# A change to a kernel

A Trainium2 kernel in raw Bass. Each change is traced through the code before it is run; then its result is given, and at the end why.

## The inputs

From the reference program:

~~~python
kernel_name = 'mk_vit_tower_d1_tok_img1024_r4_d0eb12'
~~~

The reference program's inputs, by name, type and shape:

~~~text
x: float32 [8, 3, 256, 256]
L0_tok_scharr: float32 [2, 1, 3, 3]
L0_attn_Wq: float32 [256, 256]
L0_attn_bq: float32 [256]
L0_attn_Wk: float32 [256, 256]
L0_attn_bk: float32 [256]
L0_attn_Wv: float32 [256, 256]
L0_attn_bv: float32 [256]
L0_attn_Wp: float32 [16, 16]
L0_ffn_ln_gamma: float32 [256]
L0_ffn_ln_beta: float32 [256]
L0_ffn_fc1_q: int32 [256, 1024]
L0_ffn_fc1_scales: float32 [2, 1024]
L0_ffn_fc1_bias: float32 [1024]
L0_ffn_fc2_q: int32 [1024, 256]
L0_ffn_fc2_scales: float32 [8, 256]
L0_ffn_fc2_bias: float32 [256]
~~~

## The kernel

This version passes the check below. Parts that the changes do not touch are left out, as marked.

~~~python
import concourse.bass as bass
from concourse import mybir
from contextlib import ExitStack
def vit_tower_kernel(nc, x, scharr, Wq, bq, Wk, bk, Wv, bv, Wp, ln_gamma, ln_beta,
                     fc1_q, fc1_scales, fc1_bias, fc2_q, fc2_scales, fc2_bias, out):
    fp32 = mybir.dt.float32
    fp32r = mybir.dt.float32r
    i32 = mybir.dt.int32
    ALU = mybir.AluOpType
    ACT = mybir.ActivationFunctionType
    AX = mybir.AxisListType
    P = 128
    B, C, N, E = x.shape
    NT = N // P
    KE = E // P
    D = Wp.shape[0]
    HEADS = E // D
    HPT = P // D
    F = fc1_q.shape[1]
    FT = F // P
    PAIRS = B // 2
    COLS = 2 * N
    EPS = 1e-5
    GRAY = (0.2989, 0.587, 0.114)
    Q_SCALE = float(D) ** -0.5
    SPLIT = 3 * D
    HALF = P // 2
    NCOL = HALF + SPLIT
    UNITS = HEADS // 2
    VW = D + 1
    OROWS = 32
    SLOTS = B * UNITS
    AHEAD = 10
    GROUPS = B * 4
    XBUF = 4
    PBUF = 11
    OBUF = 6
# ... lines 38 to 46 left out
    ident = at("ident", 16, [P, P], fp32)
# ... lines 48 to 72 left out
    negrow = at("negrow", 18.75, [NCOL, 2, N], fp32r)
    b2 = at("b2", 20.75, [P, E], fp32)
    att = at("att", 21.75, [P, 2, E], fp32)
    negmax = at("negmax", 23.75, [P, 2, UNITS, 2, NT], fp32)
    recip = at("recip", 24, [P, 2, HEADS], fp32)
    negsplit = at("negsplit", 24.125, [P, NT, NCOL], fp32)
    vals = at("vals", 25, [P, B, NT, HEADS * VW + 16], fp32)
# ... lines 80 to 84 left out
    halo = at("halo", 89.25, [96, B, E], fp32r)
# ... lines 86 to 97 left out
    qs = at("qs", 143, [P, 2, UNITS, COLS], fp32r)
    ks = at("ks", 175, [P, 2, UNITS, COLS], fp32r)
    halo_x = at("halo_x", 143, [32, B, E], fp32)
# ... lines 101 to 109 left out
    wp_rep = at("wp_rep", 172.5, [P, D], fp32)
    probs = at("probs", 43, [P, PBUF, NT * N], fp32)
    otr_b = at("otr_b", 65, [P, 2, N], fp32)
    otr_a = at("otr_a", 139, [P, 4, N], fp32)
# ... lines 114 to 131 left out
    def otr_of(G):
        r = G % OBUF
        return otr_a[:, r] if r < 4 else otr_b[:, r - 4]
    ctx = ExitStack()
    with ctx:
        def sem(name):
            return ctx.enter_context(nc.semaphore(name))
        bank = [ctx.enter_context(nc.psum_tensor(f"bank{r}", [P, COLS], fp32)) for r in range(8)]
        p2 = bank[3:7]
        av = bank[7]
# ... lines 142 to 181 left out
        s_store = [sem(f"qk_stored{i}") for i in range(4)]
        s_load = [[sem(f"qk_loaded{r}{m}") for m in range(KE)] for r in range(2)]
        s_ent = sem("ring_filled")
        s_done = sem("ring_freed")
        s_neg = sem("neg_rows_copied")
        s_split = sem("neg_max_split")
        s_p2 = sem("p2_scores")
# ... lines 189 to 194 stand in the diff
        s_w2s = sem("w2_scaled")
        s_w2r = sem("w2_ready")
        s_b2 = sem("b2_halved")
        s_bn = sem("statistics2")
        s_mv2 = sem("moments2")
        s_n3 = sem("n3_ready")
        s_nt = sem("nt_ready")
# ... lines 202 to 210 left out
        turns = []
        for p in range(-1, PAIRS):
            if p + 1 < PAIRS:
                turns.extend(("tok", p + 1, i) for i in range(2 if p >= 0 else 4))
            if p >= 0:
                if p + 1 < PAIRS:
                    turns.extend(("xt", p, kf) for kf in range(KE))
                    turns.extend(("tok", p + 1, i) for i in (2, 3))
                for i in range(6):
                    turns.append(("qkv", p, i))
                    if (p, i) == XT_LAST:
                        turns.extend(("xt", p + 1, kf) for kf in range(KE))
        turn = {key: n for n, key in enumerate(turns)}
        last_turns = [[key for key in turns if turn[key] % 4 == r][-1] for r in range(4)]
# ... lines 225 to 230 left out
            n = turn[key]
            if n >= 4:
                eng.wait_ge(s_free[n % 4], n // 4)
        def wait_read(eng, key):
            n = turn[key]
            eng.wait_ge(s_free[n % 4], n // 4 + 1)
        def filled(key):
# ... lines 238 to 265 stand in the diff
            if neg_after(s):
                entries.append(("neg",) + neg_after(s))
            if out_after(s):
                entries.append(("out",) + out_after(s))
            if s in N3_AT:
                entries.append(("n3",) + N3_AT[s])
        for p in range(1, PAIRS):
            entries.extend(("n3", p, kf) for kf in range(KE))
        entry = {key: n for n, key in enumerate(entries)}
        assert len(entry) == len(entries)
        drained = {key: n for n, key in enumerate(key for key in entries if key[0] != "neg")}
        ebank, before, held = {}, {}, {}
# ... lines 278 to 284 stand in the diff
            held[r] = key
        in_b = [[key for key in entries if ebank[key] == r and not (key[0] == "n3" and key[1] >= 1)][-1] for r in range(3)]
        def entry_bank(key):
            return bank[ebank[key]]
        def wait_entry(eng, key):
            eng.wait_ge(s_ent, entry[key] + 1)
        def wait_drained(eng, key):
            if key[0] == "neg":
# ... lines 293 to 302 stand in the diff
        block = ctx.enter_context(nc.Block())
        @block.sync
        def _(eng):
            def load_x(b):
                if b >= XBUF:
                    eng.wait_ge(s_gray, b - XBUF + 1)
                eng.dma_start(xr[:, b % XBUF], x[b].rearrange("c (t p) w -> p c t w", p=P)).then_inc(s_x[b % XBUF], 16)
            def store_qk(p, i):
                op, m = QKV[i]
                wait_read(eng, ("qkv", p, i))
                for part, src in enumerate((qk_h, qk_l)):
                    eng.dma_start(qk_dram[p, op, part, m * P:(m + 1) * P, :], src[:, i, :].bitcast(fp32)).then_inc(s_store[i], 16)
            def load_qk(p, m, k):
# ... lines 316 to 320 left out
                src = qk_dram[p, op, part, m * P:(m + 1) * P, :].rearrange("(u v d) t -> v d u t", v=2, d=D)[v]
# ... lines 322 to 325 left out
            def load_ffn(layer, part):
                q, sc, tiles = ((fc1_q, fc1_scales, KE), (fc2_q, fc2_scales, FT))[layer]
                lo, hi = (part % 2) * tiles // 2, (part % 2 + 1) * tiles // 2
                n = KE * F // tiles
                if part < 2:
                    src = q.rearrange("(k p) n -> p k n", p=P)[:, lo:hi]
                    eng.dma_start(wraw[:, lo * n:hi * n].rearrange("p (k n) -> p k n", k=hi - lo), src).then_inc(s_wraw, 16)
                else:
                    src = sc[lo:hi].rearrange("(a g) n -> a (g n)", a=1).broadcast_to([P, (hi - lo) * n])
                    eng.dma_start(wscale[:, lo * n:hi * n], src).then_inc(s_wraw, 16)
            eng.dma_start(s_all[:], scharr.rearrange("k o a b -> o (k a b)").broadcast_to([P, 18])).then_inc(s_scharr, 16)
# ... lines 337 to 340 left out
            eng.dma_start(wp_rep[:], Wp.unsqueeze(0).broadcast_to([HPT, D, D])).then_inc(s_wpd, 16)
# ... lines 342 to 346 left out
            for t in range(NT):
                eng.dma_start(bv2[:, t, :], bv.rearrange("(a n) -> a n", a=1).broadcast_to([P, E])).then_inc(s_wld, 16)
            for dst, src in ((gamma, ln_gamma), (beta, ln_beta), (b1col, fc1_bias)):
                eng.dma_start(dst[:], src.rearrange("(m p) -> p m", p=P), allow_slow_non_contiguous=True).then_inc(s_small, 16)
            eng.dma_start(b2[:], fc2_bias.rearrange("(a n) -> a n", a=1).broadcast_to([P, E])).then_inc(s_small, 16)
            for b in range(4, B):
# ... lines 353 to 363 left out
            eng.wait_ge(s_glp, B - 2)
# ... lines 365 to 376 left out
            wait_filled(eng, ("qkv", PAIRS - 1, 0))
            for i in range(2):
                eng.wait_ge(s_store[i], 32 * PAIRS)
            for part in range(4):
                load_ffn(0, part)
            for s in range(SLOTS):
                for p in (2, 3):
                    first = UNITS * (2 * p - 3) + 4
                    for m in range(KE):
                        k = s - first - 4 * m
                        if 0 <= k < 4:
                            if k == 0:
                                stored(p, m)
# ... lines 390 to 401 stand in the diff
                    eng.wait_ge(s_osb, 4 * p + j + 1)
                    eng.dma_start(out[2 * p + b, h * P:(h + 1) * P, :], osb[:, h, b * E:(b + 1) * E]).then_inc(s_out[h], 16)
            for r in range(2):
                eng.wait_ge(s_out[r], 32 * PAIRS)
        @block.gpsimd
        def _(eng):
            chain = [0]
            def link(ins):
                chain[0] += 1
                ins.then_inc(s_pl, 1)
                eng.wait_ge(s_pl, chain[0])
            eng.memset(ident[:], 0.0).then_inc(s_zero, 1)
# ... lines 414 to 418 left out
            eng.affine_select(out=ident[:], in_=ident[:], compare_op=ALU.not_equal, fill=1.0,
# ... lines 420 to 432 left out
            for dy in range(3):
                for dx in range(3):
                    w = s_all[:, 9 + 3 * dy + dx:9 + 3 * dy + dx + 1]
                    dst = bandp[:, dy - 1, dx] if dy else band1[:, dx]
                    ins = eng.tensor_scalar(dst, masks[:, dy], w, 0.5, ALU.mult, ALU.mult)
# ... lines 438 to 440 left out
            eng.memset(vals[:, :, :, 0:HEADS * VW].rearrange("p b t (h v) -> p (b t) h v", v=VW)[:, :, :, D:VW], 1.0).then_inc(s_zero, 1)
            eng.memset(vals[:].rearrange("p b t n -> p (b t) n")[:, :, HEADS * VW:], 0.0).then_inc(s_zero, 1)
            eng.wait_ge(s_wpd, 48)
            diag = wp_diag[:].rearrange("p (h e) -> p h e", e=D)
            link(eng.affine_select(out=diag, in_=wp_rep[:].unsqueeze(1).broadcast_to([P, HPT, D]), compare_op=ALU.is_ge, fill=0.0,
                                   base=0, pattern=[[-D, HPT], [0, D]], channel_multiplier=1))
            eng.affine_select(out=diag, in_=diag, compare_op=ALU.is_ge, fill=0.0,
                              base=D - 1, pattern=[[D, HPT], [0, D]], channel_multiplier=-1).then_inc(s_diag, 1)
            def gray_low(b):
                p = b // 2
                eng.wait_ge(s_grayh, b + 1)
                if p >= 2:
                    wait_filled(eng, ("tok", p - 2, 3))
                eng.tensor_tensor(gray_l[:, p % 2, :, b % 2, 1:E + 1], gray[:, b % 2],
                                  gray_h[:, p % 2, :, b % 2, 1:E + 1].bitcast(fp32), ALU.subtract).then_inc(s_glp, 1)
            def tok_rstd(p, t):
                js = slice(2 * t, 2 * t + 2)
                eng.wait_ge(s_mv, NT * p + t + 1)
                link(eng.tensor_scalar(vareps[:, js], mv[:, js, 1], EPS, 1.0, ALU.add, ALU.mult))
                eng.tensor_tensor(rstd[:, js], vareps[:, js], mhalf[:, js], ALU.pow).then_inc(s_rstd, 1)
            def split_max(b, half):
                u = 2 * b + half
                wait_drained(eng, ("head", UNITS * b + 4 * half + 3, 1))
                if u >= 1:
                    wait_entry(eng, ("neg", (u - 1) // 2, (u - 1) % 2))
                src = negmax[:, b % 2, half * 4:(half + 1) * 4].rearrange("p u v t -> p v t u")
                hi, lo = ([negsplit[:, :, HALF * v + 4 * part:HALF * v + 4 * part + 4] for v in range(2)] for part in range(2))
                for v in range(2):
                    ins = eng.tensor_scalar(hi[v].bitcast(fp32r), src[:, v], 1.0, 0.0, ALU.mult, ALU.add)
                link(ins)
                for v in range(2):
                    ins = eng.tensor_tensor(lo[v], src[:, v], hi[v], ALU.subtract)
# ... lines 473 to 479 stand in the diff
                var = mv[:, :, 1]
                if i == 0:
                    eng.wait_ge(s_mv2, p + 1)
                    link(eng.tensor_scalar(vareps[:], var, EPS, 1.0, ALU.add, ALU.mult))
                    link(eng.tensor_tensor(rstd[:], vareps[:], mhalf[:], ALU.pow))
                elif i == 1:
                    link(eng.tensor_tensor(share[:], rstd[:], rstd[:], ALU.mult))
                    link(eng.tensor_tensor(share[:], share[:], var, ALU.mult))
                    link(eng.tensor_scalar(share[:], share[:], EPS, 1.0, ALU.add, ALU.mult))
                elif i == 2:
                    link(eng.tensor_tensor(rstd2[:], share[:], mhalf[:], ALU.pow))
                elif i == 3:
                    eng.tensor_tensor(rboth[:], rstd[:], rstd2[:], ALU.mult)
                    eng.tensor_scalar(rplus[:, p], rstd[:], 1.0, 1.0, ALU.add, ALU.mult)
                    link(eng.tensor_scalar(nmean[:], mv[:, :, 0], -1.0, 0.0, ALU.mult, ALU.add))
                    link(eng.tensor_tensor(nshift[:, p], nmean[:], rstd[:], ALU.mult))
                else:
                    for j in (2 * i - 8, 2 * i - 7):
                        ins = eng.tensor_scalar(n3[p][:, j // 2, j % 2, :], hid[:, p, j // 2, j % 2, :], nmean[:, j:j + 1], rboth[:, j:j + 1],
                                                ALU.add, ALU.mult)
                    if i == 4:
                        link(ins)
                    else:
                        ins.then_inc(s_n3, 1)
                        eng.wait_ge(s_n3, p + 1)
            def residual(p, j):
                h = hid[:, p, j // 2, j % 2, :]
                link(eng.tensor_scalar(h, h, rplus[:, p, j:j + 1], nshift[:, p, j:j + 1], ALU.mult, ALU.add))
                eng.tensor_tensor(h, h, b2[:], ALU.add).then_inc(s_res, 1)
            def w1_step(i):
                k, i = i // 6, i % 6
                cols = slice(k * F, (k + 1) * F)
                full = w1full[:, cols]
                if i == 0:
# ... lines 514 to 517 left out
                    link(eng.tensor_scalar(full, wraw[:, cols], -128.0, 1.0, ALU.add, ALU.mult))
                elif i in (1, 2):
                    h = slice((i - 1) * F // 2, i * F // 2)
                    ins = eng.tensor_tensor(full[:, h], full[:, h], wscale[:, cols][:, h], ALU.mult)
# ... lines 522 to 526 left out
                elif i == 3:
                    link(eng.tensor_scalar(w1_h[:, k], full, 1.0, 0.0, ALU.mult, ALU.add))
                else:
                    h = slice((i - 4) * F // 2, (i - 3) * F // 2)
                    eng.tensor_tensor(w1_l[:, k, h], full[:, h], w1_h[:, k, h].bitcast(fp32), ALU.subtract).then_inc(s_w1r, 1)
            def w2_step(i):
                k, i = i // 6, i % 6
                cols = slice(k * F, (k + 1) * F)
                full = wraw[:, cols].bitcast(fp32)
                w2h, w2l = (w[:].rearrange("p f e -> p (f e)")[:, cols] for w in (w2_h, w2_l))
                if i == 0:
                    eng.wait_ge(s_wraw, 16 * 8)
                    link(eng.tensor_scalar(full, wraw[:, cols], -128.0, 0.5, ALU.add, ALU.mult))
                elif i in (1, 2):
                    h = slice((i - 1) * F // 2, i * F // 2)
                    link(eng.tensor_tensor(full[:, h], full[:, h], wscale[:, cols][:, h], ALU.mult))
                elif i == 3:
                    link(eng.tensor_scalar(w2h, full, 1.0, 0.0, ALU.mult, ALU.add))
                else:
                    h = slice((i - 4) * F // 2, (i - 3) * F // 2)
                    eng.tensor_tensor(w2l[:, h], full[:, h], w2h[:, h].bitcast(fp32), ALU.subtract).then_inc(s_w2r, 1)
# ... lines 548 to 553 left out
            gray_low(4)
            gray_low(5)
            tok_rstd(2, 0)
            tok_rstd(2, 1)
            gray_low(6)
            gray_low(7)
            tok_rstd(3, 0)
# ... lines 561 to 573 stand in the diff
                    eng.wait_ge(s_small, 16 * 4)
                    link(eng.tensor_scalar(b2[:], b2[:], 0.5, 0.0, ALU.mult, ALU.add))
                if s in spare:
# ... lines 577 to 588 stand in the diff
            for p in range(PAIRS):
                for j in range(4):
                    residual(p, j)
                if p + 2 < PAIRS:
                    for i in range(6):
                        normalise(p + 2, i)
        @block.vector
        def _(eng):
            chain = [0]
            def link(ins):
                chain[0] += 1
                ins.then_inc(s_dv, 1)
                eng.wait_ge(s_dv, chain[0])
# ... lines 602 to 609 left out
            for dy in range(3):
                for dx in range(3):
                    w = s_all[:, 3 * dy + dx:3 * dy + dx + 1]
                    if dy == 0:
                        ins = eng.tensor_scalar(band[:, dx], masks[:, dy], w, None, ALU.mult)
                    else:
                        ins = eng.scalar_tensor_tensor(out=band[:, dx], in0=masks[:, dy], scalar=w,
                                                       in1=band[:, dx], op0=ALU.mult, op1=ALU.add)
                link(ins)
            link(eng.tensor_scalar(band_h[:, 0], band[:], 0.5, None, ALU.mult))
            eng.scalar_tensor_tensor(out=band_l[:, 0].rearrange("p d j -> p (d j)"), in0=band[:].rearrange("p d j -> p (d j)"),
                                     scalar=0.5, in1=band_h[:, 0].rearrange("p d j -> p (d j)").bitcast(fp32),
                                     op0=ALU.mult, op1=ALU.subtract).then_inc(s_band, 1)
            def gray_add(b):
                g = gray[:, b % 2]
                eng.wait_ge(s_gray0, b + 1)
                link(eng.scalar_tensor_tensor(out=g, in0=xr[:, b % XBUF, 1], scalar=GRAY[1], in1=g, op0=ALU.mult, op1=ALU.add))
                eng.scalar_tensor_tensor(out=g, in0=xr[:, b % XBUF, 2], scalar=GRAY[2], in1=g, op0=ALU.mult, op1=ALU.add).then_inc(s_gray, 1)
# ... lines 628 to 636 left out
            for t in range(NT):
                dy = 2 if t == 0 else 0
                ins = eng.tensor_tensor(halo_p[:, t], halo_m[:, t].unsqueeze(1).broadcast_to([P, 2, 3]),
                                        s_all[:].rearrange("p (k a) -> p k a", k=2)[:, :, 3 * dy:3 * dy + 3], ALU.mult)
            link(ins)
            link(eng.tensor_reduce(halo_w[:], halo_p[:].rearrange("p t k x -> p (t k) x"), AX.X, ALU.add))
            link(eng.tensor_scalar(halo_wh[:], halo_w[:], 0.5, None, ALU.mult))
            link(eng.scalar_tensor_tensor(out=halo_wl[:], in0=halo_w[:], scalar=0.5, in1=halo_wh[:].bitcast(fp32),
                                          op0=ALU.mult, op1=ALU.subtract))
# ... lines 646 to 656 left out
            link(eng.tensor_reduce(picked[:], ident[:].rearrange("p (v c r u) -> p u v c r", v=2, c=8, r=2)[:, :, :, 0], AX.XY, ALU.add))
# ... lines 658 to 667 left out
            halo_low(slice(0, 2), 1)
            gray_add(2)
            gray_add(3)
            halo_low(slice(2, B), 2)
# ... lines 672 to 674 left out
            def weights(op):
# ... lines 676 to 678 left out
                cols = slice(op * E, (op + 1) * E)
                link(eng.tensor_scalar(wqk_h[:, :, cols], folded, scale, None, ALU.mult))
                eng.scalar_tensor_tensor(out=wqk_l[:, :, cols], in0=folded, scalar=scale, in1=wqk_h[:, :, cols].bitcast(fp32),
                                         op0=ALU.mult, op1=ALU.subtract).then_inc(s_wready, 1)
                eng.wait_ge(s_fold, 3)
                eng.tensor_scalar(qk_bias[:, op], bank[0][:, KE * op:KE * (op + 1)], scale, None, ALU.mult).then_inc(s_wready, 1)
            def edges(p, t):
                wait_read(eng, ("tok", p, 2 * t))
                wait_read(eng, ("tok", p, 2 * t + 1))
# ... lines 688 to 699 left out
            def tok_normalise(p, t):
# ... lines 701 to 703 left out
                for j in (2 * t, 2 * t + 1):
                    ins = eng.tensor_scalar(xn[:, j // 2, j % 2, :], hid[:, p, j // 2, j % 2, :], mv[:, j, 0:1], rstd[:, j:j + 1],
                                            ALU.subtract, ALU.mult)
# ... lines 707 to 712 left out
            def qkv_out(p, i):
                key = ("qkv", p, i)
                if QKV[i] is None:
                    b = 2 * p + i - 4
                    wait_filled(eng, key)
                    for t in range(NT):
                        dst = vals[:, b, t, 0:HEADS * VW].rearrange("p (h v) -> p h v", v=VW)[:, :, 0:D]
                        src = turn_bank(key)[:, t * E:(t + 1) * E].rearrange("p (h d) -> p h d", d=D)
                        ins = eng.tensor_tensor(dst, src, bv2[:, t].rearrange("p (h d) -> p h d", d=D), ALU.add)
# ... lines 722 to 729 left out
            def largest(k):
                b, u = k // UNITS, k % UNITS
                if b >= 2 and u % 4 == 0:
                    eng.wait_ge(s_split, 2 * (b - 2) + u // 4 + 1)
                for v in range(2):
                    key = ("head", k, v)
                    wait_entry(eng, key)
                    eng.tensor_reduce(negmax[:, b % 2, u, v], entry_bank(key)[:, :].rearrange("p (t k) -> p t k", t=NT),
                                      AX.X, ALU.max, negate=True).then_inc(s_done, 1)
            def scale_out(b, t):
                u = NT * b + t
                key = ("out", b, t)
                wait_entry(eng, key)
                v = entry_bank(key)[:, :].rearrange("p (h r) -> p h r", r=OROWS)
                link(eng.reciprocal(recip[:, t], v[:, :, D]))
                if u >= 2:
# ... lines 746 to 754 stand in the diff
                    eng.wait_ge(s_h2, 2 * NT * (p + 1))
                    if p >= 1:
                        eng.wait_ge(s_mv2, p)
                    eng.bn_stats(stats[:, j, :], hid[:, p, j // 2, j % 2, :]).then_inc(s_bn, 1)
                else:
                    eng.wait_ge(s_bn, 4 * (p + 1))
                    if p >= 1:
# ... lines 762 to 765 left out
            def nt_parts(p, kf):
# ... lines 767 to 777 left out
                eng.tensor_scalar(ntf[:, kf], entry_bank(key)[:, :], gamma[:, kf:kf + 1], beta[:, kf:kf + 1], ALU.mult, ALU.add).then_inc(s_done, 1)
# ... lines 779 to 797 left out
            tok_normalise(0, 1)
            for op in range(2):
                weights(op)
            for p in range(PAIRS):
                more = p + 1 < PAIRS
                if more:
                    edges(p + 1, 0)
# ... lines 805 to 815 stand in the diff
                    if i == 0 and p + 2 < PAIRS:
# ... lines 817 to 824 stand in the diff
            for s in range(END):
                if s + AHEAD < SLOTS:
# ... lines 827 to 832 stand in the diff
                    if first <= s < first + 5:
                        moments2(p, s - first)
                if s in N3_AT:
                    nt_parts(*N3_AT[s])
            for n in range(PAIRS * FT):
                y_low(n)
                for p in range(2, PAIRS):
# ... lines 840 to 849 left out
        def _(eng):
# ... lines 851 to 860 left out
            def gray_scale(b):
# ... lines 862 to 864 left out
                elif b >= 4:
                    eng.wait_ge(s_glp, b - 3)
                eng.activation(gray[:, b % 2], xr[:, b % XBUF, 0], ACT.Copy, scale=GRAY[0]).then_inc(s_gray0, 1)
            def gray_high(b):
                p = b // 2
                eng.wait_ge(s_gray, b + 1)
                if p >= 2:
                    wait_filled(eng, ("tok", p - 2, 3))
# ... lines 873 to 876 left out
            def edge(p, i):
                key = ("tok", p, i)
# ... lines 879 to 887 left out
            def xt_high(p, kf):
                key = ("xt", p, kf)
                wait_filled(eng, key)
                if p == PAIRS - 1:
                    wait_filled(eng, ("tok", p, 3))
                elif p >= 1:
                    wait_filled(eng, ("qkv", p - 1, 5))
                eng.activation(norms_of(p)[0][:, kf], turn_bank(key)[:, :], ACT.Copy).then_inc(s_hi, 1)
            def qk_high(p, i):
                op, m = QKV[i]
                key = ("qkv", p, i)
# ... lines 899 to 902 left out
            def exp_head(n):
                eng.wait_ge(s_p2, n // 2 + 1)
                if n == 0:
                    eng.wait_ge(s_gray, B)
                if n >= PBUF:
                    eng.wait_ge(s_av, (n - PBUF) // 4 + 1)
                eng.activation(probs[:, n % PBUF], p2[n % 4][:, :], ACT.Exp).then_inc(s_exp, 1)
            def neg_rows(b, half):
                key = ("neg", b, half)
                wait_entry(eng, key)
                if b >= 1:
                    eng.wait_ge(s_p2, UNITS * (b - 1) + 4 * (half + 1))
                eng.activation(negrow[:, half], entry_bank(key)[0:NCOL, 0:N], ACT.Copy).then_inc(s_neg, 1)
            def copy_av(G):
# ... lines 917 to 924 stand in the diff
                src = bank[F1_BANKS[n % 3]][:, :]
                eng.wait_ge(s_f1, n + 1)
                if p >= 2:
                    eng.wait_ge(s_f2, 4 * (p - 1))
                eng.activation(y_h[:, p % 2, f], src, ACT.Silu, bias=b1col[:, f:f + 1])
                if n >= 2:
                    eng.wait_ge(s_y, n - 1)
# ... lines 932 to 937 left out
            halo_high(slice(0, 2))
# ... lines 939 to 943 left out
            halo_high(slice(2, B))
# ... lines 945 to 950 left out
            for p in range(PAIRS):
# ... lines 952 to 957 left out
                if p + 2 < PAIRS:
                    gray_scale(2 * p + 4)
                if more:
                    edge(p + 1, 2)
                    edge(p + 1, 3)
                if p + 2 < PAIRS:
                    gray_high(2 * p + 4)
# ... lines 965 to 976 stand in the diff
                if s % 2 == 1 and 3 <= s < SLOTS - 1:
                    copy_av((s - 3) // 2)
                if neg_after(s):
                    neg_rows(*neg_after(s))
            eng.activation(unused[:], ident[:, 0:1], ACT.Silu)
            eng.wait_ge(s_small, 16 * 4)
            for n in range(PAIRS * FT):
                silu(n)
        @block.tensor
        def _(eng):
# ... lines 987 to 991 left out
            def tok(p, i):
                t, k = i // 2, i % 2
                key = ("tok", p, i)
                wait_freed(eng, key)
                if p == 0 and i == 1:
                    eng.wait_ge(s_band1, 1)
                if i == 0:
                    if p == 0:
                        eng.wait_ge(s_glv, 2)
                    else:
                        eng.wait_ge(s_glp, 2 * p)
                dst = turn_bank(key)[:, :].rearrange("p (b e) -> p b e", b=2)
                product(dst, [((band_h[:, k, dx], band_l[:, k, dx]),
                               (gray_h[:, p % 2, t, :, dx:dx + E], gray_l[:, p % 2, t, :, dx:dx + E])) for dx in range(3)], more_after=True)
                if p == 0 and i == 0:
                    eng.wait_ge(s_halo_b, 1)
                    eng.wait_ge(s_halo_l, 1)
                if p == 1 and i == 0:
                    eng.wait_ge(s_halo_l, 2)
                eng.matmul(dst, halo_b[:, t, k], halo[:, 2 * p:2 * p + 2, :], start=False, stop=True).then_inc(filled(key), 1)
            def keep_busy(n):
                for i in range(n):
                    eng.transpose(bank[7][:, 0:P], ident[:], ident[:])
            def xt(p, kf):
# ... lines 1016 to 1019 left out
                for b in range(2):
                    for t in range(NT):
                        c = (NT * b + t) * P
                        ins = eng.transpose(turn_bank(key)[:, c:c + P], xn[:, t, b, kf * P:(kf + 1) * P], ident[:])
                ins.then_inc(filled(key), 1)
            def qkv(p, i):
                key = ("qkv", p, i)
# ... lines 1027 to 1031 left out
                if QKV[i] is None:
# ... lines 1033 to 1039 left out
                    op, m = QKV[i]
                    c = op * E + m * P
                    ins = product(turn_bank(key)[:, :], [((wqk_h[:, kf, c:c + P], wqk_l[:, kf, c:c + P]), (xh[:, kf], xl[:, kf]))
                                                         for kf in range(KE)])
                ins.then_inc(filled(key), 1)
            def scores_by_query(k):
                b, u = k // UNITS, k % UNITS
# ... lines 1047 to 1054 stand in the diff
                        ins = eng.matmul(entry_bank(("head", k, v))[:, t * N:(t + 1) * N], qs[rows, r, u, c + t * P:c + (t + 1) * P],
                                         ks[rows, r, u, c:c + N], start=True, stop=True)
                        if t == NT - 1:
                            ins.then_inc(s_ent, 1)
            def scores_by_key(s):
                b, u = s // UNITS, s % UNITS
                r, c = (b // 2) % 2, (b % 2) * N
                n = 2 * s
                if s == 0:
                    eng.wait_ge(s_pick, 1)
                if u % 4 == 0:
                    wait_drained(eng, ("neg", b, u // 4))
                if s < 2:
                    for q in ((0,), (1, 2))[s]:
                        wait_read(eng, last_turns[q])
                if n >= 4:
                    eng.wait_ge(s_exp, n - 2)
                for v in range(2):
                    rows = slice(HALF * v, HALF * v + SPLIT)
                    eng.matmul(p2[(n + v) % 4][:, :].rearrange("p (t n) -> p t n", t=NT), pick[rows, u % 4:u % 4 + 1].broadcast_to([SPLIT, P]),
                               negrow[rows, u // 4].unsqueeze(1).broadcast_to([SPLIT, NT, N]), start=True, stop=False)
                for t in range(NT):
                    for v in range(2):
                        rows = slice(HALF * v, HALF * v + SPLIT)
                        ins = eng.matmul(p2[(n + v) % 4][:, t * N:(t + 1) * N], ks[rows, r, u, c + t * P:c + (t + 1) * P],
                                         qs[rows, r, u, c:c + N], start=False, stop=t == NT - 1)
                ins.then_inc(s_p2, 1)
# ... lines 1082 to 1088 stand in the diff
                        for i in (4, 5):
                            wait_read(eng, ("qkv", PAIRS - 1, i))
                    else:
                        eng.wait_ge(s_ot, G)
                for j in range(4):
                    h = 4 * g + j
                    ins = eng.matmul(av[OROWS * j:OROWS * (j + 1), 0:N], vals[:, b, t, h * VW:h * VW + OROWS],
                                     probs[:, (4 * G + j) % PBUF, t * N:(t + 1) * N], start=t == 0, stop=t == NT - 1)
                if t == NT - 1:
                    ins.then_inc(s_av, 1)
            def neg(b, half):
                key = ("neg", b, half)
                wait_room(eng, key)
                eng.wait_ge(s_split, 2 * b + half + 1)
# ... lines 1103 to 1108 stand in the diff
                eng.wait_ge(s_ot, 4 * (b + 1))
                for g in range(4):
                    ins = eng.transpose(entry_bank(key)[:, g * P:(g + 1) * P], otr_of(4 * b + g)[:, t * P:(t + 1) * P], ident[:])
                ins.then_inc(s_ent, 1)
            def n3_transposed(p, kf):
                key = ("n3", p, kf)
                wait_room(eng, key)
                eng.wait_ge(s_n3, p + 1)
                for j in range(4):
                    ins = eng.transpose(entry_bank(key)[:, j * P:(j + 1) * P], n3[p][:, j // 2, j % 2, kf * P:(kf + 1) * P], ident[:])
                ins.then_inc(s_ent, 1)
            def fc1(n, ks_=range(KE)):
                p, f = n // FT, n % FT
                r = F1_BANKS[n % 3]
                if ks_[0] == 0:
# ... lines 1124 to 1127 left out
                    elif n == 2:
                        eng.wait_ge(s_exp, 2 * SLOTS)
# ... lines 1130 to 1138 left out
            def fc2(p, f, js=range(4)):
                eng.wait_ge(s_y, FT * p + f + 1)
                if f == 0 and p == 0:
                    eng.wait_ge(s_w2r, 4)
                    eng.wait_ge(s_exp, B * HEADS)
                    eng.wait_ge(s_ot, GROUPS)
                for j in js:
                    if f == 0 and p >= 1:
                        eng.wait_ge(s_osb, 4 * (p - 1) + j + 1)
                    rows = slice(j * P, (j + 1) * P)
# ... lines 1149 to 1154 left out
            for op in range(2):
                for m in range(KE):
                    for kf in range(KE):
                        c = (m * KE + kf) * P
                        ins = eng.transpose(bank[op][:, c:c + P], wsrc[:, op, kf, m * P:(m + 1) * P], ident[:])
# ... lines 1160 to 1162 left out
            for i in range(4):
                tok(0, i)
# ... lines 1165 to 1167 left out
                for kf in range(KE):
                    for m in range(KE):
                        c = (m * KE + kf) * P
                        ins = eng.matmul(bank[2 + op][:, kf * E + m * P:kf * E + (m + 1) * P], wtr[:, op, c:c + P], wp_diag[:],
                                         start=True, stop=True)
                ins.then_inc(s_fold, 1)
            for op in range(2):
# ... lines 1175 to 1197 stand in the diff
            for s in range(END):
                if s % 2 == 0 and s + AHEAD < SLOTS:
                    scores_by_query(s + AHEAD)
                if s < SLOTS:
                    scores_by_key(s)
                if s % 2 == 1 and s + AHEAD < SLOTS:
                    scores_by_query(s + AHEAD)
# ... lines 1205 to 1210 stand in the diff
                if neg_after(s):
                    neg(*neg_after(s))
                if out_after(s):
                    out_rows(*out_after(s))
                if s in N3_AT:
                    n3_transposed(*N3_AT[s])
                if s in F1_AT:
# ... lines 1218 to 1233 left out
def kernel(**inputs):
# ... lines 1235 to 1240 left out
    for name in _INS:
        a = _np.ascontiguousarray(inputs[name])
        arrays[f"in_{name}"] = a
        args.append(nc.dram_tensor(f"in_{name}", a.shape, _mybir.dt.from_np(a.dtype), kind="ExternalInput").ap())
    args.append(nc.dram_tensor("out_0", (8, 256, 256), _mybir.dt.float32, kind="ExternalOutput").ap())
# ... lines 1246 to 1248 left out
~~~

## The check

Each version is built for the chip and then run in the instruction-level simulator with its race detector on. The run must end, and the outputs must be finite and agree with the reference within bounds. A version can fail by a data race, a semaphore race, a deadlock, NaN or inf, wrong values, a read of memory that it has not written, or a refusal by the build. The simulator fills memory that was never written with NaN and refuses most reads of bytes that still belong to an earlier tile.

## Change 1, to the kernel above

~~~diff
--- before.py
+++ after.py
@@ -189,6 +189,7 @@
         s_exp = sem("exps")
         s_av = sem("av_groups")
         s_ot = sem("av_copied")
+        s_half = sem("out_halves_scaled")
         s_h2 = sem("attention_added")
         s_w1f = sem("w1_full")
         s_w1r = sem("w1_ready")
@@ -238,28 +239,34 @@
             return s_fill[turn[key] % 4]
         def freed(key):
             return s_free[turn[key] % 4]
-        HEAD_AT = {(2, 0): 0, (2, 1): 1, (2, 2): 2, (2, 3): 3, (2, 4): 4, (2, 5): 5, (3, 0): 6, (3, 1): 7, (3, 3): 8, (3, 4): 9}
-        NEG_AT = {(3, 1): 0, (3, 3): 1}
+        HEAD_AT = {("tok", 3, 1): 0, ("tok", 3, 3): 1, ("qkv", 2, 0): 2, ("qkv", 2, 2): 3, ("qkv", 2, 3): 4, ("qkv", 2, 5): 5,
+                   ("qkv", 3, 0): 6, ("qkv", 3, 1): 7, ("qkv", 3, 3): 8, ("qkv", 3, 4): 9}
+        NEG_AT = {("qkv", 2, 5): 0, ("qkv", 3, 4): 1}
         def neg_after(s):
             b, i = s // UNITS, s % UNITS
             if i in (3, 7) and b + 1 < B:
                 return (b + 1, i // 4)
+        def half_at(s):
+            b, i = s // UNITS - 1, s % UNITS
+            if 0 <= b < B - 1 and i % 2 == 1:
+                return 4 * b + i // 2
+        def halves_before(s):
+            return sum(1 for q in range(s) if half_at(q) is not None)
         def out_after(s):
-            b, i = s // UNITS - 1, s % UNITS
-            if b >= 0 and i in ((3, 5) if b < B - 1 else (3, 4)):
-                return (b, i // 4 if b == B - 1 else (i - 3) // 2)
+            if s in (SLOTS + 3, SLOTS + 4):
+                return (B - 1, s - SLOTS - 3)
         END = SLOTS + 5
         N3_AT = {SLOTS - 9: (0, 0), SLOTS - 7: (0, 1)}
         F1_AT = {SLOTS + (-5, -3, -1, 0, 2, 3)[i]: (i // KE, i % KE) for i in range(6)}
         entries = []
         def head_entries(k):
             entries.extend(("head", k, v) for v in range(2))
-        for p in range(PAIRS):
-            for i in range(6):
-                if (p, i) in NEG_AT:
-                    entries.append(("neg", 0, NEG_AT[p, i]))
-                if (p, i) in HEAD_AT:
-                    head_entries(HEAD_AT[p, i])
+        for key in turns:
+            if key in NEG_AT:
+                entries.append(("neg", 0, NEG_AT[key]))
+            if key in HEAD_AT:
+                head_entries(HEAD_AT[key])
+        in_a = len(entries)
         for s in range(END):
             if s + AHEAD < SLOTS:
                 head_entries(s + AHEAD)
@@ -278,7 +285,7 @@
         wide = max(n for n, key in enumerate(entries) if key[0] == "head") + 1
         for n, key in enumerate(entries):
             if n < wide:
-                r = n % 3
+                r = n % 4 if n < in_a else n % 3
             else:
                 r = 1 if key == ("n3", 0, 1) else 0
             ebank[key], before[key] = r, held.get(r)
@@ -293,10 +300,13 @@
                 eng.wait_ge(s_neg, 2 * key[1] + key[2] + 1)
             else:
                 eng.wait_ge(s_done, drained[key] + 1)
-        def wait_room(eng, key):
-            if before[key]:
-                wait_drained(eng, before[key])
-        LN_AT = (SLOTS - 24, SLOTS - 10)
+        def wait_room(eng, *keys):
+            used = sorted((before[key] for key in keys if before[key]), key=lambda key: entry[key])
+            for kind in (True, False):
+                last = [key for key in used if (key[0] == "neg") == kind][-1:]
+                if last:
+                    wait_drained(eng, last[0])
+        LN_AT = (SLOTS - 32, SLOTS - 10)
         F1_BANKS = (2, 1, 3)
         N3_MADE = {FT * (p - 1) + kf: (p, kf) for p in range(1, PAIRS) for kf in range(KE)}
         N3_READ = {n + 2: key for n, key in N3_MADE.items()}
@@ -390,12 +400,12 @@
                             eng.wait_ge(s_p2, max(s, UNITS * (2 * p - 3) + 4 * (m + 1)))
                             for i in range(3 * k, 3 * k + 3):
                                 load_qk(p, m, i)
-                if s in (23, 24):
-                    if s == 23:
+                if s in (19, 20):
+                    if s == 19:
                         eng.wait_ge(s_w1f, 2)
                     eng.wait_ge(s_p2, s)
-                    load_ffn(1, 2 * s - 46)
-                    load_ffn(1, 2 * s - 45)
+                    load_ffn(1, 2 * s - 38)
+                    load_ffn(1, 2 * s - 37)
             for p in range(PAIRS):
                 for j in range(4):
                     h, b = j // 2, j % 2
@@ -473,7 +483,10 @@
                 ins.then_inc(s_split, 1)
             def add_attention(b, t):
                 u = NT * b + t
-                wait_drained(eng, ("out", b, t))
+                if b < B - 1:
+                    eng.wait_ge(s_half, 4 * b + 2 * t + 2)
+                else:
+                    wait_drained(eng, ("out", b, t))
                 h = hid[:, b // 2, t, b % 2, :]
                 eng.tensor_tensor(h, h, att[:, u % 2, :], ALU.add).then_inc(s_h2, 1)
             def normalise(p, i):
@@ -561,13 +574,15 @@
             tok_rstd(3, 1)
             split_max(0, 0)
             split_max(0, 1)
-            spare = [s for s in range(8, SLOTS - 8) if s % 8 in (0, 2, 3, 6, 7)]
+            spare = [s for s in range(6, SLOTS - 8) if s % 8 in (0, 2, 3, 4, 6, 7)]
             for s in range(END):
                 b = s // UNITS
                 if s % UNITS == 1 and b + 1 < B:
                     split_max(b + 1, 0)
                 if s % UNITS == 5 and b + 1 < B:
                     split_max(b + 1, 1)
+                if half_at(s) is not None and half_at(s) % 2 == 1:
+                    add_attention(b - 1, half_at(s) // 2 % 2)
                 if out_after(s):
                     add_attention(*out_after(s))
                 if s == 9:
@@ -577,12 +592,10 @@
                     n = spare.index(s)
                     if n < 12:
                         w1_step(n)
-                    elif n < 24:
-                        w2_step(n - 12)
-                    elif n < 29:
-                        normalise(0, n - 24)
-                        if n == 28:
-                            normalise(0, 5)
+                    elif 15 <= n < 27:
+                        w2_step(n - 15)
+                    elif 27 <= n < 33:
+                        normalise(0, n - 27)
                 if SLOTS - 5 <= s < SLOTS - 2:
                     for i in range(2):
                         normalise(1, 2 * (s - SLOTS + 5) + i)
@@ -746,9 +759,18 @@
                     eng.wait_ge(s_h2, u - 1)
                 eng.tensor_tensor(att[:, u % 2, :].rearrange("p (h d) -> p h d", d=D), v[:, :, 0:D],
                                   recip[:, t].unsqueeze(2).broadcast_to([P, HEADS, D]), ALU.mult).then_inc(s_done, 1)
+            def scale_half(s, n):
+                u, g = n // 2, n % 2
+                eng.wait_ge(s_ot, (s - 3) // 2 + 1)
+                v = av[:, N:].rearrange("p (h r) -> p h r", r=OROWS)
+                half = slice(g * UNITS, (g + 1) * UNITS)
+                link(eng.reciprocal(recip[:, u % 2, half], v[:, :, D]))
+                if u >= 2:
+                    eng.wait_ge(s_h2, u - 1)
+                eng.tensor_tensor(att[:, u % 2, :].rearrange("p (h d) -> p h d", d=D)[:, half], v[:, :, 0:D],
+                                  recip[:, u % 2, half].unsqueeze(2).broadcast_to([P, UNITS, D]), ALU.mult).then_inc(s_half, 1)
             def copy_av(G):
                 eng.wait_ge(s_av, G + 1)
-                wait_entry(eng, ("out", (G - OBUF) // 4, NT - 1))
                 eng.tensor_copy(otr_of(G), av[:, 0:N]).then_inc(s_ot, 1)
             def moments2(p, j):
                 if j < 4:
@@ -805,11 +827,17 @@
                 if more:
                     for kf in range(KE):
                         xt_low(p, kf)
+                    for i in range(2):
+                        if ("tok", p + 1, i) in HEAD_AT:
+                            largest(HEAD_AT["tok", p + 1, i])
                     tok_moments(p + 1, 0)
                     if p + 2 < PAIRS:
                         gray_add(2 * p + 4)
                     edges(p + 1, 1)
                     tok_moments(p + 1, 1)
+                    for i in (2, 3):
+                        if ("tok", p + 1, i) in HEAD_AT:
+                            largest(HEAD_AT["tok", p + 1, i])
                     tok_normalise(p + 1, 0)
                 for i in range(6):
                     qkv_out(p, i)
@@ -817,8 +845,8 @@
                         gray_add(2 * p + 5)
                     if i == 0 and more:
                         tok_normalise(p + 1, 1)
-                    if (p, i) in HEAD_AT:
-                        largest(HEAD_AT[p, i])
+                    if ("qkv", p, i) in HEAD_AT:
+                        largest(HEAD_AT["qkv", p, i])
                     if (p, i) == XT_LAST:
                         for kf in range(KE):
                             xt_low(p + 1, kf)
@@ -827,6 +855,8 @@
                     largest(s + AHEAD)
                 if s in (SLOTS - 1, SLOTS + 1):
                     copy_av((s - 3) // 2)
+                if half_at(s) is not None:
+                    scale_half(s, half_at(s))
                 if out_after(s):
                     scale_out(*out_after(s))
                 for p, first in enumerate(LN_AT):
@@ -917,8 +947,6 @@
                 eng.wait_ge(s_av, G + 1)
                 if G == 0:
                     wait_read(eng, ("qkv", PAIRS - 1, 5))
-                if G >= OBUF:
-                    wait_entry(eng, ("out", (G - OBUF) // 4, NT - 1))
                 eng.activation(otr_of(G), av[:, 0:N], ACT.Copy).then_inc(s_ot, 1)
             def silu(n):
                 p, f = n // FT, n % FT
@@ -965,12 +993,13 @@
                     gray_scale(2 * p + 5)
                 if p == 0:
                     eng.wait_ge(s_wready, 5)
+                if p == PAIRS - 1:
+                    neg_rows(0, 0)
                 for i in range(4):
                     qk_high(p, i)
                     if i == 1 and p + 2 < PAIRS:
                         gray_high(2 * p + 5)
-                    if (p, i) in NEG_AT:
-                        neg_rows(0, NEG_AT[p, i])
+            neg_rows(0, 1)
             for s in range(SLOTS):
                 exp_head(2 * s)
                 exp_head(2 * s + 1)
@@ -1047,8 +1076,7 @@
                 r, c = (b // 2) % 2, (b % 2) * N
                 if b % 2 == 0 and u % 4 == 0:
                     eng.wait_ge(s_load[r][u // 4], 16 * 12 * (b // 4 + 1))
-                for v in range(2):
-                    wait_room(eng, ("head", k, v))
+                wait_room(eng, ("head", k, 0), ("head", k, 1))
                 for t in range(NT):
                     for v in range(2):
                         rows = slice(HALF * v, HALF * v + SPLIT)
@@ -1082,7 +1110,11 @@
             def attend(G, t):
                 b, g = G // 4, G % 4
                 if t == 0:
-                    eng.wait_ge(s_exp, 4 * (G + 1))
+                    s = 2 * G + 3
+                    if s >= SLOTS:
+                        eng.wait_ge(s_exp, 4 * (G + 1))
+                    if halves_before(s) and half_at(s) is None:
+                        eng.wait_ge(s_half, halves_before(s))
                     if G == 0:
                         eng.wait_ge(s_zero, 4)
                         wait_read(eng, last_turns[3])
@@ -1103,6 +1135,13 @@
                 for t in range(NT):
                     ins = eng.transpose(entry_bank(key)[0:NCOL, t * P:(t + 1) * P], negsplit[:, t], ident[:])
                 ins.then_inc(s_ent, 1)
+            def out_half(s, n):
+                b, t, g = n // 4, n // 2 % 2, n % 2
+                eng.wait_ge(s_ot, (s - 3) // 2)
+                if n >= 1:
+                    eng.wait_ge(s_half, n)
+                for i in range(2):
+                    eng.transpose(av[:, N + i * P:N + (i + 1) * P], otr_of(4 * b + 2 * g + i)[:, t * P:(t + 1) * P], ident[:])
             def out_rows(b, t):
                 key = ("out", b, t)
                 wait_room(eng, key)
@@ -1175,23 +1214,27 @@
                 for m in range(KE):
                     ins = eng.matmul(bank[0][:, KE * op + m:KE * op + m + 1], wp_diag[:], qk_bcol[:, op, m:m + 1], start=True, stop=True)
             ins.then_inc(s_fold, 1)
+            def behind(*key):
+                if key in NEG_AT:
+                    neg(0, NEG_AT[key])
+                if key in HEAD_AT:
+                    scores_by_query(HEAD_AT[key])
             for p in range(PAIRS):
                 more = p + 1 < PAIRS
                 if more:
-                    tok(p + 1, 0)
-                    tok(p + 1, 1)
+                    for i in range(2):
+                        tok(p + 1, i)
+                        behind("tok", p + 1, i)
                     for kf in range(KE):
                         xt(p, kf)
-                    tok(p + 1, 2)
-                    tok(p + 1, 3)
+                    for i in (2, 3):
+                        tok(p + 1, i)
+                        behind("tok", p + 1, i)
                 if p == 0:
                     eng.wait_ge(s_wready, 5)
                 for i in range(6):
                     qkv(p, i)
-                    if (p, i) in NEG_AT:
-                        neg(0, NEG_AT[p, i])
-                    if (p, i) in HEAD_AT:
-                        scores_by_query(HEAD_AT[p, i])
+                    behind("qkv", p, i)
                     if (p, i) == XT_LAST:
                         for kf in range(KE):
                             xt(p + 1, kf)
@@ -1205,6 +1248,8 @@
                 if s == 1:
                     wait_read(eng, last_turns[3])
                     keep_busy(8)
+                if half_at(s) is not None:
+                    out_half(s, half_at(s))
                 if s % 2 == 1 and 0 <= s - 3 < 2 * GROUPS:
                     for t in range(NT):
                         attend((s - 3) // 2, t)
~~~

### Trace

1. Hunks in order.
- New semaphore `s_half`.
- `HEAD_AT`/`NEG_AT` re-keyed by turn; `half_at`, `halves_before` added; `out_after` only at s = 67, 68; `in_a` counts the early entries.
- Entry banks become `n % 4` for n < `in_a`: bank 3 joins the ring.
- `wait_room` takes several keys; `LN_AT` starts at 32.
- Second FFN load moves to s = 19, 20.
- `add_attention` waits `s_half` for b < 7.
- gpsimd schedule: `spare`, w2 and normalise positions.
- Vector: `scale_half` reads `av[:, N:]`, writes `recip`, `att`; both `copy_av` lose their `("out", ...)` waits.
- Vector, scalar and tensor follow the new keys; `neg_rows(0, 0)` comes before `qk_high(3, 0)`, `neg_rows(0, 1)` after `qk_high(3, 3)`.
- `attend` drops its `s_exp` wait for s < 64 and gains an `s_half` wait; `out_half` transposes into bank 7.

2. Sizes. E = N = 256 from the output shape and `entry_bank(...)` use, KE = 2, D = 16 (HEADS = 16, UNITS = 8), B = 8, PAIRS = 4, SLOTS = 64, GROUPS = 32. D agrees with `GROUPS = B * 4` times four heads each. `half_at(s)` runs n = 0 at s = 9, n = 1 at s = 11, n = 4 at s = 17, n = 27 at s = 63.

3. Are the removed `otr` waits covered? Group G overwrites the slot of G - 6. Slot of group 4b is last read by n%4 = 2, at s = 8b+13; its overwriter 4b+6 is attended at s = 8b+15. Groups 4b+2 and 4b+3 are last read at 8b+15 and overwritten by groups attended at 8b+19 and 8b+21. The copy waits `s_av` ≥ G+1, put on a matmul behind those transposes, and the Trainium skill's TensorE page says matmuls start and complete in program order. Covered.

4. Does `out_half` read finished copies? At s = 9 it waits `s_ot` ≥ 3 and reads groups 0, 1; at s = 11 it waits 4 and reads 2, 3; at s = 63 it waits 30 and reads groups 26, 27. All are copied by then.

5. Bank 7 is now shared by attend columns 0:256 and transposed columns 256:512, so any PE write against a vector read would collide. `scale_half(s)` waits `s_ot` ≥ (s-3)//2 + 1, so attend and its copy at s are finished. The next PE write, `out_half` at s+2, waits `s_half` ≥ n for its own n, meaning the previous half is done. At s = 65 there is no half, and `eng.wait_ge(s_half, halves_before(s))` waits 28. The bank is alternated correctly. The `start=t == 0` of attend clears bits in the bank, not data, per the PSUM page of the Trainium skill, so the transposes survive.

6. The dropped `s_exp` wait: attend(G) needs 4G+4 exps. At s = 2G+3, `scores_by_key(s)` earlier in the same iteration waits n - 2 = 2(2G+3) - 2 = 4G+4. Equal. G = 31 at s = 65 keeps its wait of 128.

7. `scale_half` data. Two groups of 4 heads × 32 columns give 8 heads; heads 8g+4i+j match `half`. `att[u % 2]` reuse waits `s_h2` ≥ u-1. `add_attention` waits 4b+2t+2: 2 for (0,0), 4 for (0,1), 28 for (6,1). The tensor_tensor takes one PSUM operand, legal. No fault.

8. Early ring. Phase A entries: head0 n 0,1; head1 2,3; head2 4,5; head3 6,7; head4 8,9; neg(0,0) 10; head5 11,12; head6 13,14; head7 15,16; head8 17,18; neg(0,1) 19; head9 20,21; `in_a` = 22. Bank 3 holds n = 3, 7, 11, 15, 19. So neg(0,1), 19 % 4 = 3, sits in bank 3, and `neg_rows(0, 1)` on scalar reads it.

9. Who else writes bank 3? `p2 = bank[3:7]`, so `p2[0]` is bank 3, and `scores_by_key(0)` with n = 0, v = 0 writes `p2[0]` with start=True. Which waits stand before it? The body is printed whole: `s_pick`; `wait_drained(eng, ("neg", b, u // 4))`, which for s = 0 is neg(0,0), `s_neg` ≥ 1; `wait_read(eng, last_turns[0])`; the `s_exp` wait applies only for n ≥ 4. Nothing names neg(0,1), which would need `s_neg` ≥ 2.

10. Is it closed indirectly? There are 48 turns and the last six are qkv(3,0..5), n 42 to 47, so `last_turns[0]` is qkv(3,2). Its reading precedes `neg_rows(0, 1)` in the scalar queue, which comes after all of `qk_high(3, 0..3)`. The PE also runs `scores_by_query(10)` first: entries 22 and 23 get banks 1 and 2, whose predecessors are n = 21 (head 9) and n = 18 (head 8), both drained through `s_done` by vector. `scores_by_query(9)` waits on n = 16, 17, heads too. Vector's `largest(9)` waits `s_ent`, raised by PE after neg(0,1) was written, not after scalar read it. `split_max(1, 0)` waits `wait_entry` on neg, again a PE increment. The exps stand behind `neg_rows` on scalar but s = 0 waits for none. The next wait on `s_neg` ≥ 2 is `wait_drained(("neg", 0, 1))` at s = 4, and s = 2 waits `s_exp` ≥ 2, both too late.

11. So the ACT copy of `entry_bank(key)[0:NCOL, 0:N]` in bank 3 and the first PE write of `p2[0]` are unordered: same bytes and a bank conflict. In time the copy may well finish first, but no semaphore says so. The old ring used banks 0 to 2 only, so `scores_by_key(0)` never needed such a wait.

12. Other bank 3 entries: n = 15 (head 7) is drained before neg(0,1) is written, by `wait_room`. Bank 3's fold use is finished by `s_wready` ≥ 5 before qkv(0,0), long before n = 3. Closed.

13. Cycles: `neg_rows(0, 0)` needs PE's neg after qkv(2,5), which needs `split_max(0, 0)`, which needs head 3, drained by vector after `qkv_out(2, 2)`. None of these needs qkv(3,0). Correction of step 2: D is inferred, but step 7 holds for it. The w2 steps begin at spare[15] = 26, after w1 ends at 20 and the loads of s = 19, 20. `normalise(0, 0)` is at 42, behind `moments2` from 32. The addresses of `n3` and the w2 tiles are left out, so their overlaps cannot be judged.

14. Weighing: the halves pipeline is sound and no deadlock shows. The one fault is the missing order between `neg_rows(0, 1)` and `scores_by_key(0)` on bank 3, present on every schedule as an absent happens-before edge. The forecast is that the race detector should report a data race there.

Verdict before the run: it fails with a data race (chance of passing: 10 in 100).

### Result

The version failed with a data race.

~~~text
PsumBankConflict: PSUM bank conflict (core 0): PE WRITE(bank3) and the earlier Activation READ(bank3) both use PSUM bank 3, partitions 0-31, and nothing orders them: the earlier instruction is Activation instruction #71 and engine PE is only synchronized with Activation instructions through #70.
Prior Instruction I-1984 : ACT Activation wait:S[ring_filled]>=20 out=[dt.float32r@negrow_76_set+256:[[512, 112], [1, 256]]] in=[dt.float32@bank3_set:[[512, 112], [1, 256]], 0, 1, 0] func=ActivationFunctionType.Copy  update:S[neg_rows_copied]++1
Current Instruction I-3151 :  PE Matmult wait:S[freed0]>=12 out=[dt.float32@bank3_set:[[512, 128], [1, 512]]] in=[dt.float32r@negrow_76_set:[[512, 48], [0, 2], [1, 256]], dt.float32r@pick_74_set:[[4, 48], [0, 128]]] start_tensor_calc=True stop_tensor_calc=False tile_size=(64, 128) tile_position=(0, 0) 
~~~

## Trying a fix

Steps 8 to 11 found this. `ring_filled>=20` is neg(0,1), entry 19, whose ACT copy reads bank3 as #71; the PE write waits only `freed0>=12`, turn 44. The first `p2[0]` write needs `s_neg` ≥ 2; waiting there keeps the four-bank early ring.

~~~diff
--- before.py
+++ after.py
@@ -1091,4 +1091,5 @@
                 if s == 0:
                     eng.wait_ge(s_pick, 1)
+                    wait_drained(eng, ("neg", 0, 1))
                 if u % 4 == 0:
                     wait_drained(eng, ("neg", b, u // 4))
~~~

`wait_drained` on neg(0,1) waits for the ACT read that last holds bank 3. That read needs only the earlier PE transpose and stands before every exp, so no cycle arises. Heads in bank 3 are already drained through `wait_room`. No bytes move. The risk is a second fault hidden behind the first, in the shared bank 7 or in unprinted overlaps of the FFN tiles moved earlier. Chance of passing: 82 in 100.

The patched version passed the check.

The pass confirms that waiting for `("neg", 0, 1)` removes the conflict; the patched version was not run on a chip. The patch cures the fault: the first matmul of `scores_by_key(0)` writes bank 3, so the order is needed. It makes the same wait at s = 4 redundant.

Two "only"s are too strong. "the PE write waits only `freed0>=12`": `s_pick` and `s_neg` ≥ 1 come first. "That read needs only the earlier PE transpose": it also queues behind `qk_high(3, 0..3)`.

## Why change 1 failed

Two engines that touch one PSUM bank and quadrant need an order between them: the rule comes from the message and from the Trainium skill's PSUM page. Before the change, `r = n % 3` kept every early entry in banks 0 to 2, so none shared a bank with `p2`.

On a chip. By the Trainium skill, an overlap raises `PSUM_COLLISION` and the reader mostly gets wrong data, so harm is possible; whether the timing overlaps was not run.

The trace in hindsight. The forecast before the run was right, and steps 8 to 11 decided it. Recounted, they hold: 22 early entries, `last_turns[0]` at turn 44, predecessors 21 and 18 for head 10.

Step 2 inferred D = 16; the message's 48 and 112 partitions agree with it. Step 12 leans on what raises `s_wready` to 5, partly left out, and step 13 leaves the `n3` and w2 addresses open; the patched version shows no reported fault there. Its pass also agrees with steps 3 to 7 on the halves pipeline in the simulator, though no run tested those hunks alone.

To carry over. When a PSUM ring is widened to a bank that a later phase writes, find the last entry in that bank and check that the later phase's first write to it is ordered after that entry's reader, by a wait of its own or through other waits.
